# A change to a kernel

A Trainium2 kernel in raw Bass. Each change is traced through the code before it is run; then its result is given, and at the end why.

## The inputs

From the reference program:

~~~python
kernel_name = 'mk_seq_postln_d2_jaxref_r4_341c7e'
~~~

The reference program's inputs, by name, type and shape:

~~~text
L0_attn_x: float32 [4, 512, 512]
L0_attn_qk_w: float32 [512, 512]
L0_attn_vg_w: float32 [1024, 512]
L0_attn_o_w: float32 [512, 512]
L0_attn_a_w: float32 [16, 512]
L0_attn_b_w: float32 [16, 512]
L0_attn_b_bias: float32 [16]
L0_attn_beta_bias: float32 [16]
L0_attn_A_log: float32 [16]
L0_attn_dt_bias: float32 [16]
L0_attn_q_conv_w: float32 [256, 1, 4]
L0_attn_k_conv_w: float32 [256, 1, 4]
L0_attn_v_conv_w: float32 [512, 1, 4]
L0_ffn_gate_weight: float32 [8, 512]
L0_ffn_gate_up_weights: float32 [8, 704, 512]
L0_ffn_down_weights: float32 [8, 512, 352]
L0_ffn_shared_gate_up: float32 [1408, 512]
L0_ffn_shared_down: float32 [512, 704]
L1_attn_in_proj_w: float32 [2048, 512]
L1_attn_conv_w: float32 [1024, 4]
L1_attn_conv_b: float32 [1024]
L1_attn_x_proj_w: float32 [160, 1024]
L1_attn_dt_proj_w: float32 [1024, 128]
L1_attn_dt_proj_b: float32 [1024]
L1_attn_A_log: float32 [1024, 16]
L1_attn_D: float32 [1024]
L1_attn_out_proj_w: float32 [512, 1024]
L1_ffn_W_up: float32 [2048, 512]
L1_ffn_W_gate: float32 [2048, 512]
L1_ffn_W_down: float32 [512, 2048]
~~~

## The kernel

This version passes the check below. Parts that the changes do not touch are left out, as marked.

~~~python
from contextlib import ExitStack
import numpy as np
import concourse.bass as bass
from concourse import mybir
F32 = mybir.dt.float32
F32R = mybir.dt.float32r
BF16 = mybir.dt.bfloat16
U32 = mybir.dt.uint32
ALU = mybir.AluOpType
ACT = mybir.ActivationFunctionType
AX_X = mybir.AxisListType.X
ds = bass.ds
P = 128
B, T, D = 4, 512, 512
KT = D // P
NTOK = B * T
H, DK, DV = 16, 16, 32
CH = 16
NCH = T // CH
HG = 2
TL = HG * B
# ... lines 22 to 28 left out
SC = NC0 - EC
# ... lines 30 to 50 left out
def build(nc, a, out):
    ctx = ExitStack()
    with ctx:
# ... lines 54 to 60 left out
        def rview(at, size, pat=None, **kw):
            nr[0] += 1
            with nc.sbuf_tensor(f"skip{nr[0]}", [P, at], F32), nc.sbuf_tensor(f"r{nr[0]}", [P, size], F32R) as v:
                pass
            v = v[:]
# ... lines 66 to 73 stand in the diff
        hal = [rview(at, 512) for at in (45056, 45568, 38912, 39424)]
        SET_AT = (8192, 25856)
        whi = [rview(at, WALL) for at in SET_AT]
        wlo = [rview(at + WALL, WALL) for at in SET_AT]
        xbh = rview(23296, 1024, "p (u k t) -> p u k t", u=2, k=KT)
        xbl = rview(24320, 1024, "p (u k t) -> p u k t", u=2, k=KT)
        ath = rview(38912, 768, "p (u m) -> p u m", u=2)
        atl = rview(39680, 768, "p (u m) -> p u m", u=2)
        txh = rview(17664, 2048, "p (k t) -> p k t", k=KT)
# ... lines 83 to 89 left out
        ar = sb("arena", [P, 47104])
        def view(at, size, pat=None, **kw):
            v = ar[:, at:at + size]
            return v.rearrange(pat, **kw) if pat else v
        x = view(0, 8192, "p (k t) -> p k t", k=KT)
        KQ = view(0, 8192, "p (s l t) -> p s l t", s=2, l=TL)
        QT = view(8192, 4096, "p (l t) -> p l t", l=TL)
# ... lines 97 to 99 left out
        MT = view(20480, 4096, "p (l t) -> p l t", l=TL)
# ... lines 101 to 106 left out
        EX = 36864
# ... lines 108 to 115 left out
        KX = view(EX, 2048, "p (s l m) -> p s l m", s=2, l=TL)
        QX = view(EX + 2048, 2048, "p (s l m) -> p s l m", s=2, l=TL)
# ... lines 118 to 124 stand in the diff
        rinv = vtok[0:64, 2:4, 256:512]
        def gram_slot(b, n):
            if b == B - 1:
                at = qks[:, n % 4]
            else:
                at = (QT[:, B - 1], QT[:, TL - 1], KQ[:, 0, B - 1], KQ[:, 0, TL - 1])[n % 4]
            return at.rearrange("p (c m) -> p c m", c=4)
        def key_rows(b, i):
            return acc[:, i] if b == B - 1 else KQ[:, 1, i * B + B - 1]
        dec = sb("dec", [P, 4, TL * NCH])
# ... lines 135 to 143 left out
        small = sb("small", [P, 64])
# ... lines 145 to 174 left out
        psum = ctx.enter_context(nc.psum_tensor("psum", [P, 8, 512], F32))
        g_scr = scratch("g_scr", (B, P, 4 * T))
# ... lines 177 to 198 left out
        def wait(eng, name, n):
            eng.wait_ge(s[name], base.get(name, 0) + n)
        for new, old, at in (
                ("vt_mm", "gt_mm", B), ("vnt_ok", "gt_row", B), ("tp_ok", "sq_ok", B), ("s_mm", "nrm_mm", B),
                ("stt_ok", "std_ok", B), ("vd_ok", "rinv_ok", B), ("ab_in2", "xload", 64), ("ab_in3", "wload", 48),
                ("kd_in0", "m_out", 16 * B), ("kd_in1", "v_in", 256), ("dvx", "bc_mm", 4 * B),
                ("xt_mm", "conv_mm", NQKV * B), ("xt_ok", "first_ok", NQKV * B), ("rk_mm", "gt_mm", B + 2 * NCH), ("sl_ok", "gt_row", B + 2 * NCH),
# ... lines 206 to 215 stand in the diff
            renew(new, old, at)
        ring = [("r", 0, 0)]
# ... lines 218 to 226 left out
        def ring_wait(pe, *tile):
# ... lines 228 to 237 left out
            elif kind == "k":
                pe.wait_ge(s["kc_ok"], 2 * b + i + 1)
            else:
                pe.wait_ge(s["g_free"], 2 + 8 * b + (4 if kind == "v" else 0) + i + 1)
        lnsq = tmpA[:]
# ... lines 243 to 254 stand in the diff
        ha = [view(at, 512) for at in (37120, 25344, 44032, 44544)]
        XT = view(8192, 8192, "p (t c) -> p t c", t=NTOK // P)
# ... lines 257 to 260 left out
        ob = view(40448, 2048, "p (u r c) -> p u r c", u=2, r=2)
# ... lines 262 to 268 stand in the diff
        r_sum = rt[:, 128:144]
        NT = NTOK // P
        hot = view(46080, 256, "p (i t e) -> p i t e", i=2, t=NT)
        both = view(46336, 128, "p (t e) -> p t e", t=NT)
# ... lines 273 to 301 left out
        ta = view(12288, 1024, "p (s t) -> p s t", s=2)
# ... lines 303 to 319 stand in the diff
            pe.wait_ge(s["ln_sq"], q + 1)
            for k in range(KT):
                for r, t in zip(rowq, colq):
                    ins = nc.tensor.matmul(psum[r, 7, 0:P], onesd[:, 0:32], lnsq[:, k, t], start=(k == 0), stop=(k == KT - 1))
            ins.then_inc(s["ln_var"], 1)
        def root_rows_act(act, q):
            act.wait_ge(s["ln_var"], q + 1)
            nc.scalar.activation(lnstd[:, 0:P], psum[:, 7, 0:P], ACT.Sqrt, bias=epsc[:, 3:4], scale=1.0 / 256).then_inc(s["ln_std"], 1)
        def inverse_rows_dve(dve, q):
            dve.wait_ge(s["ln_std"], q + 1)
            if q:
                wait(dve, "ln_b", 4 * q)
            nc.vector.reciprocal(lnrs[:, 0:P], lnstd[:, 0:P]).then_inc(s["ln_c2"], 1)
        def spread_rows_pe(pe, q):
            pe.wait_ge(s["ln_c2"], q + 1)
            for n, r in enumerate(rowq):
                if n >= 2:
                    wait(pe, "ln_b", 4 * q + n - 1)
                nc.tensor.matmul(psum[:, 6 + n % 2, colq[n // 2]], onesd[r, :], lnrs[r, 0:P], start=True, stop=True).then_inc(s["ln_b"], 1)
        def apply_rows_dve(dve, q):
            xb = x[:, :, q * T:(q + 1) * T].rearrange("p k (h w t) -> p k h w t", h=2, w=2)
            wait(dve, "ln_b", 4 * q + 4)
            for w in range(2):
                rs = psum[:, 6 + w, 0:2 * P].rearrange("p (h t) -> p h t", h=2).unsqueeze(1).broadcast_to([P, KT, 2, P])
                ins = nc.vector.tensor_tensor(xb[:, :, :, w], xb[:, :, :, w], rs, ALU.mult)
            ins.then_inc(s["ln_done"], 1)
# ... lines 346 to 348 left out
        def square_act(act, q):
            act.wait_ge(s["ln_c"], q + 1)
            nc.scalar.activation(lnsq, x[:, :, (q % B) * T:(q % B + 1) * T], ACT.Square).then_inc(s["ln_sq"], 1)
# ... lines 352 to 357 left out
        def center_dve(dve, q):
            v = nc.vector
            xb = x[:, :, (q % B) * T:(q % B + 1) * T]
            dve.wait_ge(s["ln_mean"], q + 1)
            v.tensor_tensor(xb, xb, psum[:, 7].unsqueeze(1).broadcast_to([P, KT, T]), ALU.subtract).then_inc(s["ln_c"], 1)
# ... lines 363 to 368 left out
        def apply_scale_dve(dve, q):
            xb = x[:, :, (q % B) * T:(q % B + 1) * T]
            dve.wait_ge(s["ln_c2"], q + 1)
            nc.vector.tensor_tensor(xb, xb, lnrs.unsqueeze(1).broadcast_to([P, KT, T]), ALU.mult).then_inc(s["ln_done"], 1)
# ... lines 373 to 375 left out
        def mean_pe(pe, q):
            mm = nc.tensor.matmul
            pe.wait_ge(s["x_ok"], q + 1)
            xb = x[:, :, (q % B) * T:(q % B + 1) * T]
# ... lines 380 to 404 left out
        def moe_sync(sp):
# ... lines 406 to 425 left out
            def tokens(k):
                u = k % 2
                if k >= 2:
                    wait(sp, "bx_mm", 2 * (k - 1))
                sp.dma_start(xr[:, u], x_scr[BLK * k:BLK * k + BLK].rearrange("(r p) c -> p r c", p=P)).then_inc(s[f"xr_in{u}"], 16)
# ... lines 431 to 491 left out
        def scan_sync(sp):
# ... lines 493 to 495 left out
            def load(kind, b, i):
                n = slot_of(kind, b, i)
                sp.wait_ge(s["cw_used"], n + 1)
                src = a["inw"][:, i + 4 * (kind == "z")] if kind != "out" else a["outw"][:, i]
# ... lines 500 to 627 left out
        def moe_act(act):
# ... lines 629 to 645 left out
            def tile_out(t):
                wait(act, "xt_mm", t + 1)
                cp(XT[:, t], psum[:, 7]).then_inc(s["xt_ok"], 1)
            def hi(k, j):
# ... lines 650 to 654 left out
                if k >= 2 and j in (0, 2):
                    wait(act, ("bu_mm", None, "bd_mm")[j], 2 * (k - 1))
# ... lines 657 to 668 left out
            def act_hi(h):
                wait(act, "bt_mm", h + 1)
                if h >= 2:
                    wait(act, "bd_mm", h - 1)
                cp(ath[:, h % 2], psum[:, 7, 0:384]).then_inc(s["bah_ok"], 1)
            def rows_out(h):
                k = h // 2
                wait(act, "bd_mm", h + 1)
# ... lines 677 to 679 left out
            def scale_rows(i):
# ... lines 681 to 683 left out
                    wait(act, "ct_mm", i - 3)
                for w, o in ((0, ytk[:, t]), (1, G[b][:, t, 1])):
# ... lines 686 to 699 stand in the diff
            for h in range(NH):
                nx = h // 2 + 1
# ... lines 702 to 716 left out
            for n in range(NA, NS2):
                silu(n)
                round_h(n)
                b, part = norm_of(n)
# ... lines 721 to 728 left out
        def scan_act(act):
            act.sem_inc(s["dt_ok"], 2)
# ... lines 731 to 881 left out
            for t, part in (("dn", 0), ("gu", 2), ("gu", 3), ("dn", 1)):
                to, name, done = (tdn, "dn1", "td_in") if t == "dn" else (tgu, "gu1", "tg_in")
                act.dma_start(to[part].rearrange("p c m -> p (c m)" if t == "dn" else "p c w m -> p (c w m)"),
                              a[name][:, 4096 * part:4096 * part + 4096]).then_inc(s[f"{done}{part}"], 16)
        def weight_part_sync(sp, k):
            w, h = divmod(k // 2, 4)
            if w < 2:
# ... lines 889 to 900 stand in the diff
            def silu(n):
# ... lines 902 to 907 left out
            def round_h(n):
                act.wait_ge(s["t_act"], n + 3)
                act.wait_ge(s["t_dn"], n + 1)
                nc.scalar.copy(tah[n % 4], ta[:, n % 2]).then_inc(s["th_ok"], 1)
            def round_x(b, i):
                k = slice(2 * i, 2 * i + 2)
                nc.scalar.copy(txh[:, k], x[:, k, b * T:(b + 1) * T]).then_inc(s["xh_ok"], 1)
            act.wait_ge(s["z_ok"], NDT * B)
            act.wait_ge(s["ln_done"], 2 * B + 1)
# ... lines 917 to 938 left out
            for i in range(2):
                half = slice(256 * i, 256 * i + 256)
                act.wait_ge(s["ln_c"], q + 1 + i)
                nc.scalar.activation(lnsq[:, :, half], x[:, :, q % B * T + 256 * i:q % B * T + 256 * i + 256], ACT.Square).then_inc(s["ln_sq"], 1)
            for i in range(2):
                half = slice(256 * i, 256 * i + 256)
                act.wait_ge(s["ln_var"], q + 1 + i)
                nc.scalar.activation(lnstd[:, half], psum[:, 7 - i, 0:256], ACT.Sqrt, bias=epsc[:, 1:2]).then_inc(s["ln_std"], 1)
        def route_dve(dve, b, ch):
            v = nc.vector
            tb = slice(4 * b, 4 * b + 4)
            dve.wait_ge(s["lg_mm"], b + 1)
            ch.link(v.tensor_copy(r_lg, psum[:, 6, 0:32].rearrange("p (t e) -> p t e", t=4)))
            for t in range(4):
                ch.link(v.max(r_top[:, t], r_lg[:, t]))
                ch.link(v.max_index(r_ix[:, t], r_top[:, t], r_lg[:, t]))
            v.tensor_tensor(r_e4[:, tb], r_top, r_top[:, :, 0:1].broadcast_to([P, 4, E]), ALU.subtract).then_inc(s["rt_d"], 1)
            ch.link(v.tensor_copy(r_ixf, r_ix[:]))
            io = iota8.unsqueeze(1).broadcast_to([P, 4, E])
            for i in range(2):
                ch.link(v.tensor_tensor(hot[:, i, tb], r_ixf[:, :, i:i + 1].broadcast_to([P, 4, E]), io, ALU.is_equal))
            v.tensor_tensor(both[:, tb], hot[:, 0, tb], hot[:, 1, tb], ALU.add).then_inc(s["mk_ok"], 1)
        def route_weights_dve(dve, ch):
            v = nc.vector
            dve.wait_ge(s["rt_a"], 1)
            ch.link(v.tensor_reduce(r_sum, r_e4, AX_X, ALU.add))
            ch.link(v.reciprocal(wtop[:, 0], r_sum))
            ch.link(v.tensor_tensor(wtop[:, 1], r_e4[:, :, 1], wtop[:, 0], ALU.mult))
        def slots_dve(dve, ch):
# ... lines 968 to 989 left out
            ch.link(v.tensor_tensor(own, hot, tot_t.unsqueeze(1).broadcast_to([P, 2, NT, E]), ALU.mult))
            slotf = cum.rearrange(flat)[:, 0:2 * NT]
            ch.link(v.tensor_reduce(slotf.rearrange("p (i t) -> p i t", i=2), own, AX_X, ALU.add))
# ... lines 993 to 996 left out
            ch.link(v.tensor_reduce(eidf, past, AX_X, ALU.add))
# ... lines 998 to 1006 stand in the diff
                u = n % 4
                dve.wait_ge(s[f"f_gin{u}"], 16 * (n // 4 + 1))
                if n >= 2:
                    dve.wait_ge(s["f_u"], n - 1)
                v.tensor_copy(guh[pair(n)], gu[slot(n)]).then_inc(s["f_gh"], 1)
                dve.wait_ge(s["f_gh"], n + 1)
                v.tensor_tensor(gul[pair(n)], gu[slot(n)], guh[pair(n)].bitcast(F32), ALU.subtract).then_inc(s["f_gs"], 1)
# ... lines 1014 to 1032 left out
            def rest_x(b):
                dve.wait_ge(s["xh_ok"], b + 1)
                v.tensor_tensor(xl[b], x[:, :, b * T:(b + 1) * T], xh[b].bitcast(F32), ALU.subtract).then_inc(s["xl_ok"], 1)
            def add_shared(b):
                xb = x[:, :, b * T:(b + 1) * T]
# ... lines 1038 to 1040 left out
                v.tensor_tensor(xb, xb, psum[:, 0:4], ALU.add).then_inc(s["sx_ok" if b < B - 1 else "x_ok"], 1)
# ... lines 1042 to 1053 left out
            def act_lo(h):
                wait(dve, "bah_ok", h + 1)
                if h >= 2:
                    wait(dve, "bd_mm", h - 1)
                v.tensor_tensor(atl[:, h % 2], psum[:, 7, 0:384], ath[:, h % 2].bitcast(F32), ALU.subtract).then_inc(s["bal_ok"], 1)
            def act_b(h):
                wait(dve, "bs_ok", h + 1)
                wait(dve, "bu_mm", h + 1)
                if h >= 2:
                    wait(dve, "bt_mm", h - 1)
                v.tensor_tensor(hact[:, h % 2, 0:FE], hsil[:, h % 2], psum[:, U_BANK[h % 2], 0:FE], ALU.mult).then_inc(s["ba_ok"], 1)
            def add_routed(i):
# ... lines 1066 to 1069 left out
                wait(dve, "ct_mm", i + 1)
                last = t == 3 and b < B - 1
# ... lines 1072 to 1092 stand in the diff
                    add_shared(0)
                for j in {NA - 3: (0,), NA - 2: (1,), NA - 1: (2, 3)}.get(n, ()):
# ... lines 1095 to 1111 left out
            for n in range(NA, NS2):
# ... lines 1113 to 1124 left out
                b, part = norm_of(n)
# ... lines 1126 to 1132 left out
        def residual_dve(dve, q):
            xb = x[:, :, (q % B) * T:(q % B + 1) * T]
            dve.wait_ge(s["y_mm"], q + 1)
            nc.vector.tensor_tensor(xb, xb, psum[:, 0:4], ALU.add).then_inc(s["x_ok"], 1)
            dve.wait_ge(s["x_ok"], q + 1)
            ln_dve(dve, q)
        def residual_tile(dve, b, m):
            xb = x[:, m, b * T:(b + 1) * T]
# ... lines 1141 to 1256 left out
        def ternary_dve(dve):
# ... lines 1258 to 1280 left out
            def residual(b):
                q = 3 * B + b
                xb = x[:, :, b * T:(b + 1) * T]
# ... lines 1284 to 1322 left out
            for m in range(KT):
                xb = x[:, m, q % B * T:q % B * T + T]
# ... lines 1325 to 1327 left out
            for i in range(2):
                xb = x[:, :, q % B * T + 256 * i:q % B * T + 256 * i + 256]
                dve.wait_ge(s["ln_mean"], q + 1 + i)
                v.tensor_tensor(xb, xb, psum[:, 7 - i, 0:256].unsqueeze(1).broadcast_to([P, KT, 256]), ALU.subtract).then_inc(s["ln_c"], 1)
            for i in range(2):
                xb, half = x[:, :, q % B * T + 256 * i:q % B * T + 256 * i + 256], slice(256 * i, 256 * i + 256)
# ... lines 1334 to 1336 left out
                v.tensor_tensor(xb, xb, lnrs[:, half].unsqueeze(1).broadcast_to([P, KT, 256]), ALU.mult).then_inc(s["ln_done"], 1)
        def logits_pe(pe, b):
            pe.wait_ge(s["ln_done"], b + 1)
            if b:
                pe.wait_ge(s["rt_d"], b)
            for t in range(4):
                for k in range(KT):
                    ins = nc.tensor.matmul(psum[:, 6, t * E:(t + 1) * E], x[:, k, b * T + t * P:b * T + (t + 1) * P], gw[:, k],
                                           start=(k == 0), stop=(k == KT - 1))
            ins.then_inc(s["lg_mm"], 1)
        G_BANK, U_BANK = (4, 0), (5, 1)
        NA = 2 * SC
# ... lines 1349 to 1361 left out
        def moe_pe(pe):
# ... lines 1363 to 1399 left out
            def tile_in(t):
                if t >= NT:
                    return
                if t == 0:
                    pe.wait_ge(s["ln_done"], B)
                else:
                    wait(pe, "xt_ok", t)
                for k in range(KT):
                    ins = tr(psum[:, 7, k * P:(k + 1) * P], x[:, k, t * P:(t + 1) * P], ident)
                ins.then_inc(s["xt_mm"], 1)
# ... lines 1410 to 1447 left out
            def act_t(h):
# ... lines 1449 to 1451 left out
                else:
                    wait(pe, "pad_ok", 1)
                    wait(pe, "xt_ok", NT)
                for j in range(3):
                    ins = tr(psum[:, 7, j * P:(j + 1) * P], hact[:, h % 2, j * P:(j + 1) * P], ident)
                ins.then_inc(s["bt_mm"], 1)
            def down_b(h):
                u = h // 2 % 2
                wait(pe, "bal_ok", h + 1)
# ... lines 1461 to 1471 left out
                ins.then_inc(s["bd_mm"], 1)
            def combine_t(i):
# ... lines 1474 to 1477 left out
                if t == 0 and b:
                    pe.wait_ge(s["x_ok"], B + b)
                for k in range(KT):
                    ins = tr(psum[:, 6, k * P:(k + 1) * P], ytk[:, t, k * P:(k + 1) * P], ident)
# ... lines 1482 to 1503 stand in the diff
                if h:
# ... lines 1505 to 1512 left out
            for n in range(NA, NS2):
                b, part = norm_of(n)
# ... lines 1515 to 1528 left out
            pe.sem_inc(s["y_mm"], B)
# ... lines 1530 to 1729 left out
        def _(sp):
# ... lines 1731 to 1767 left out
            for b in range(B):
# ... lines 1769 to 1782 left out
                sp.dma_start(g_scr[b], gst.rearrange("p c t -> p (c t)")).then_inc(s["g_out"], 16)
# ... lines 1784 to 1801 left out
            sp.wait_ge(s["k_out"], 32 * B)
# ... lines 1803 to 1817 stand in the diff
            scan_sync(sp)
# ... lines 1819 to 1821 left out
        def _(pool):
# ... lines 1823 to 1826 left out
            nc.gpsimd.memset(onesd[:], 1.0 / D).then_inc(s["ini"], 1)
# ... lines 1828 to 1832 left out
            def expand(dst, src, i, done):
                l = dst.shape[1]
                nc.gpsimd.tensor_tensor(dst.rearrange("p l (h j) -> p l h j", h=8),
                                        src[:, :, ds(i * CH, CH)].unsqueeze(2).broadcast_to([P, l, 8, CH]),
                                        bmask.unsqueeze(1).unsqueeze(3).broadcast_to([P, l, 8, CH]),
                                        ALU.mult).then_inc(done, 1)
            for n in range(16 * B):
# ... lines 1840 to 1843 left out
                if n >= 4:
                    pool.wait_ge(s["g1_mm"], n - 3)
                nc.gpsimd.tensor_tensor(gram_slot(b, n).rearrange("p c (h j) -> p c h j", h=8),
                                        KQ[:, 0, l, t:t + 64].rearrange("p (c j) -> p c j", c=4).unsqueeze(2).broadcast_to([P, 4, 8, CH]),
                                        bmask.unsqueeze(1).unsqueeze(3).broadcast_to([P, 4, 8, CH]),
                                        ALU.mult).then_inc(s["kx_ok"], 1)
            pool.wait_ge(s["g1_mm"], 16 * B)
            pool.wait_ge(s["qs_ok"], NQKV * B)
            pool.wait_ge(s["t_out"], 128 * (B - 1))
# ... lines 1853 to 1866 stand in the diff
            wait(pool, "hs_ok", 1)
# ... lines 1868 to 1871 left out
            g.tensor_scalar(hsel, hsel, 0.0, 1.0 / DV, ALU.is_equal, ALU.mult).then_inc(s["hs_ok"], 1)
            g.tensor_scalar(hselT, hselT, 0.0, None, ALU.is_equal).then_inc(s["hs_ok"], 1)
# ... lines 1874 to 1878 left out
        def _(act):
            ch = Chain(act, s["ach"])
            act.wait_ge(s["ini"], 4)
            act.sem_inc(s["o_ok"], 2)
            act.wait_ge(s["consts"], 16)
            act.sem_inc(s["g_free"], 2)
# ... lines 1885 to 1888 left out
            def keys_copy(b, i):
                act.wait_ge(s["kc_mm"], 2 * b + i + 1)
                if b and b < B - 1:
                    act.wait_ge(s["k_out"], 32 * b)
                nc.scalar.copy(key_rows(b, i), psum[:, ring_bank("k", b, i)]).then_inc(s["kc_ok"], 1)
# ... lines 1894 to 1942 left out
            def chain_a(x, y, q=None, n=0):
                if x:
                    hg, i, u = x
                    act.wait_ge(s["ks_mm"], 2 * i + hg + 1)
                    nc.scalar.copy(kst[:, hg], psum[:, 6, 0:P]).then_inc(s["kst_ok"], 1)
                if y:
# ... lines 1949 to 1953 left out
                    nc.scalar.copy(stt[:, g], psum[:, 6, P:2 * P]).then_inc(s["stt_ok"], 1)
                if q is not None:
                    weight_sum_act(act, q, n)
                if x:
                    act.wait_ge(s["tr_mm"], 4 + 2 * i + hg + 1)
                    nc.scalar.copy(vnt[:, hg], psum[:, hg, 0:P]).then_inc(s["vnt_ok"], 1)
                if y:
                    act.wait_ge(s["o_mm"], 4 + 2 * k + g + 1)
# ... lines 1962 to 1970 stand in the diff
                u = i % 2
                chain_a((1, i, u), (0, i, u))
                chain_a((0, i + 1, 1 - u), (1, i, u))
            chain_a((1, NCH - 1, 1), (0, NCH - 1, 1))
            chain_a(None, (1, NCH - 1, 1))
            def o_square(b):
                if b:
                    act.wait_ge(s["ms_mm"], b)
                for j in range(KT):
                    wait(act, "o_re", 4 * b + j + 1)
                    nc.scalar.activation(osq[:, j], psum[:, 4 + j % 2], ACT.Square).then_inc(s["osq_ok"], 1)
            def o_root(b):
                if b:
                    wait(act, "ob_mm", b)
                act.wait_ge(s["ms_mm"], b + 1)
                nc.scalar.activation(ostd, psum[:, 4, 0:P], ACT.Sqrt, bias=epsc[:, 2:3]).then_inc(s["ostd_ok"], 1)
# ... lines 1987 to 2003 stand in the diff
        @block.vector
        def _(dve):
# ... lines 2006 to 2009 left out
            dve.sem_inc(s["conv_ok"], 2)
            dve.sem_inc(s["tl_ok"], 2)
            dve.sem_inc(s["bc_used"], 4)
            dve.sem_inc(s["ab_used"], 2)
            c3 = "p (c i) -> p c i"
            def gram_evict(b, k):
                n, l, at = 4 * b + k, k // 2 * B + b, slice(256 * (k % 2), 256 * (k % 2) + 256)
                dve.wait_ge(s["g1_mm"], 4 * n + 4)
                g = psum[:, n % 2].rearrange("p (c w i) -> p c w i", w=2, i=CH)
                v.tensor_tensor(MT[:, l, at].rearrange(c3, i=CH), g[:, :, 0], LTB[:, l, at].rearrange(c3, i=CH), ALU.mult)
                v.tensor_tensor(AT[:, l, at].rearrange(c3, i=CH), g[:, :, 1], LT[:, l, at].rearrange(c3, i=CH), ALU.mult
                                ).then_inc(s["g_ev"], 1)
# ... lines 2022 to 2036 left out
                    dve.sem_inc(s["pt_ok"], 1)
# ... lines 2038 to 2134 left out
            dve.wait_ge(s["t_in"], 16 * B)
            dve.wait_ge(s["g_free"], 2 + 8 * B)
            dve.wait_ge(s["kc_ok"], 2 * B)
            gcp = psum[:, 7, 0:TL * NCH].rearrange("p (l c) -> p l c", l=TL)
            bmp = psum[:, 7, TL * NCH:TL * NCH + 8]
            ch.link(v.tensor_copy(gcp, gC))
            ch.link(v.tensor_copy(bmp, bmask))
            def expand(dst, src, i, done):
                v.tensor_tensor(dst.rearrange("p l (h j) -> p l h j", h=8),
                                src[:, :, ds(i * CH, CH)].unsqueeze(2).broadcast_to([P, B, 8, CH]),
                                bmp.unsqueeze(1).unsqueeze(3).broadcast_to([P, B, 8, CH]), ALU.mult).then_inc(done, 1)
# ... lines 2146 to 2152 stand in the diff
                    ly = slice(g * B, g * B + B)
                    wait(dve, "vt_mm", 2 * k + g + 1)
                    v.tensor_tensor(Vd[:, ly], psum[:, 4 + g, P:2 * P].rearrange("p (l v) -> p l v", l=B),
                                    dcol[:, ly, ds(k, 1)].broadcast_to([P, B, DV]), ALU.mult).then_inc(s["vd_ok"], 1)
                if x:
                    hg, i, u = x
                    lx = slice(hg * B, hg * B + B)
                    dve.wait_ge(s["kst_mm"], 2 * i + hg + 1)
                    v.tensor_tensor(R[:, lx], psum[:, 4 + hg, 0:P].rearrange("p (l v) -> p l v", l=B),
                                    nbg[:, lx, ds(i, 1)].broadcast_to([P, B, DV]), ALU.mult).then_inc(s["r_ok"], 1)
                    dve.wait_ge(s["o_mm"], 4 + 2 * i + hg - 1)
                    expand(AX_[:, lx], AT[:, lx], i, s["ax_ok"])
                if y:
                    wait(dve, "dvx", 2 * k + g + 1)
                    wait(dve, "s_mm", 2 * k + g + 1)
                    v.tensor_tensor(S[:, 1 - w, ly], S[:, 1 - w, ly], psum[:, 4 + g, 2 * P:3 * P].rearrange("p (l v) -> p l v", l=B),
                                    ALU.add).then_inc(s["s_ok"], 1)
                    if more:
# ... lines 2171 to 2179 stand in the diff
                    i = 2 * half + u
                    chain_v((1, i, u), (0, i, u))
                    chain_v((0, i + 1, 1 - u), (1, i, u))
            i = NCH - 2
            chain_v((1, i, 0), (0, i, 0))
            chain_v((0, i + 1, 1), (1, i, 0))
            chain_v((1, i + 1, 1), (0, i + 1, 1), more=False)
            chain_v(None, (1, i + 1, 1), more=False)
            def times_gate(b):
                u = b % 2
                dve.wait_ge(s[f"ol_in{u}"], 16 * (b // 2 + 1))
                if b >= 2:
# ... lines 2192 to 2198 stand in the diff
            def times_inverse(b):
                dve.wait_ge(s["og_ok"], 4 * b + 4)
                wait(dve, "ob_mm", b + 1)
                for q, t in enumerate(colq):
                    o = ot[:, b % 2, :, t]
                    v.tensor_tensor(o, o, psum[:, q].rearrange("p (j t) -> p j t", j=KT), ALU.mult).then_inc(s["on2"], 1)
            scales_dve(dve, ch)
# ... lines 2206 to 2225 stand in the diff
        @block.tensor
        def _(pe):
# ... lines 2228 to 2230 left out
            pe.sem_inc(s["o_mm"], 4)
            pe.sem_inc(s["tr_mm"], 4)
            pe.sem_inc(s["cw_used"], 2)
            pe.sem_inc(s["red_mm"], 4)
            pe.sem_inc(s["t_dn"], 4)
            def keys_t(b, i):
# ... lines 2237 to 2240 left out
                ins.then_inc(s["kc_mm"], 1)
            def gram_group(b, k):
                n, l = 4 * b + k, k // 2 * B + b
                if n >= 2:
                    pe.wait_ge(s["g_ev"], n - 1)
                for j in range(4):
# ... lines 2247 to 2250 left out
                    ins.then_inc(s["g1_mm"], 1)
            for b in range(B):
                pe.wait_ge(s["xload"], 64)
                xb = xin[:, :, b * T:(b + 1) * T]
# ... lines 2255 to 2258 left out
                def gate_rows(b):
                    xb = xin[:, :, b * T:(b + 1) * T]
# ... lines 2261 to 2325 left out
            pe.wait_ge(s["g_ev"], 4 * B)
            pe.wait_ge(s["pt_ok"], B)
# ... lines 2328 to 2330 left out
            def chain_t(x, y):
# ... lines 2332 to 2338 stand in the diff
                        mm(tr[q], V[:, l, i], TX[:, u, l], start=True, stop=False)
                    pe.wait_ge(s["kx2_ok"], i + 1)
                    pe.wait_ge(s["s_ok"], 2 + 2 * i + hg - 1)
                    for l, q in heads(hg):
                        ins = mm(psum[q, 6, 0:P], S[:, u, l], KX[:, u, l], start=True, stop=True)
                    ins.then_inc(s["ks_mm"], 1)
# ... lines 2345 to 2348 left out
                if x:
                    pe.wait_ge(s["qx_ok"], i + 1)
# ... lines 2351 to 2354 left out
                    nc.tensor.transpose(psum[:, 4 + hg, 0:P], kst[:, hg], ident).then_inc(s["kst_mm"], 1)
                if y:
# ... lines 2357 to 2362 left out
                    pe.wait_ge(s["ax_ok"], 2 * k + g + 1)
# ... lines 2364 to 2382 left out
            def values_back(b, j):
# ... lines 2384 to 2392 left out
                ins.then_inc(s["o_re"], 1)
            def mean_squares(b):
                pe.wait_ge(s["osq_ok"], 4 * b + 4)
                pe.wait_ge(s["og_ok"], 4 * b + 3)
# ... lines 2397 to 2400 left out
            def spread_roots(b):
# ... lines 2402 to 2405 left out
                ins.then_inc(s["ob_mm"], 1)
            pe.wait_ge(s["o_ok"], 2 + 2 * NCH)
            pe.wait_ge(s["s_ok"], 2 + 2 * NCH)
            pe.wait_ge(s["ab_ok"], 48)
            mm(psum[:, 7, 0:48], onesd[:], small[:, 16:64], start=True, stop=True).then_inc(s["sum_mm"], 1)
            for j in range(KT):
                values_back(0, j)
            wait(pe, "hs_ok", 3)
# ... lines 2414 to 2416 left out
            for b in range(B):
                pe.wait_ge(s["on2"], 4 * (b + 1))
                if b:
                    pe.wait_ge(s["x_ok"], b)
# ... lines 2421 to 2440 stand in the diff
def kernel(**inp):
# ... lines 2442 to 2477 left out
        np.eye(P, dtype=f), selk, selkT, bones, delta, smask, bmask, dl16, iota8, convw, hp,
# ... lines 2479 to 2528 left out
~~~

## The check

Each version is built for the chip and then run in the instruction-level simulator with its race detector on. The run must end, and the outputs must be finite and agree with the reference within bounds. A version can fail by a data race, a semaphore race, a deadlock, NaN or inf, wrong values, a read of memory that it has not written, or a refusal by the build. The simulator fills memory that was never written with NaN and refuses most reads of bytes that still belong to an earlier tile.

## Change 1, to the kernel above

~~~diff
--- before.py
+++ after.py
@@ -66,8 +66,8 @@
             return v.rearrange(pat, **kw) if pat else v
         xh = [rview(at, 2048, "p (k t) -> p k t", k=KT) for at in (21248, 32000, 25856, 16896)]
         xl = [rview(at, 2048, "p (k t) -> p k t", k=KT) for at in (23296, 34048, 27904, 18944)]
-        guh = [rview(at, 2 * D) for at in (37888, 38912, 33024, 34048)]
-        gul = [rview(at, 2 * D) for at in (39936, 40960, 35072, 36096)]
+        guh = [rview(at, 2 * D) for at in (37888, 39936, 33024, 34048)]
+        gul = [rview(at, 2 * D) for at in (38912, 40960, 35072, 36096)]
         dnh = [rview(at, D) for at in (41984, 42496, 37120, 37632)]
         dnl = [rview(at, D) for at in (43008, 43520, 38144, 42496)]
         hah = [rview(at, 512) for at in (44032, 44544, 45056, 45568)]
@@ -118,7 +118,7 @@
         TX = view(EX + 4096, 2048, "p (s l m) -> p s l m", s=2, l=TL)
         AX_ = view(EX + 6144, 1024, "p (l m) -> p l m", l=TL)
         KDX = view(EX + 7168, 2048, "p (s l m) -> p s l m", s=2, l=TL)
-        absw = [view(4096 + 1024 * i, 1024, "p (c m) -> p c m", c=2) for i in range(4)]
+        absw = [view(at, 1024, "p (c m) -> p c m", c=2) for at in (4096, 5120, 46080)]
         tmpA = sb("tmpA", [P, 4, 512])
         ptmp = tmpA[:, 0:2].rearrange("p a t -> p (a t)")
         std = vtok[0:64, 0:2, 256:512]
@@ -206,10 +206,10 @@
                 ("rk_ini", "sq_ok", B + NCH), ("sh_mm", "nrm_mm", B + 2 * NCH), ("sx_ok", "std_ok", B + 2 * NCH), ("wh_ok", "rinv_ok", B + 2 * NCH),
                 ("wl_ok", "bc_mm", 4 * B + 2 * NCH), ("bx_mm", "g_mm", 8 * B), ("bxh_ok", "ab_mm", 2 * B), ("bxl_ok", "gt_a", 2 * B),
                 ("bg_mm", "gt_d", 2 * B), ("bu_mm", "qs_ok", NQKV * B), ("bs_ok", "kx_ok", 16 * B), ("ba_ok", "kx2_ok", NCH),
-                ("bt_mm", "qx_ok", NCH), ("bah_ok", "tx_ok", NCH), ("bal_ok", "ax_ok", 2 * NCH), ("bd_mm", "ks_mm", 2 * NCH),
+                ("bt_mm", "qx_ok", NCH), ("bah_ok", "tx_ok", 0), ("bal_ok", "ax_ok", 2 * NCH), ("bd_mm", "ks_mm", 2 * NCH),
                 ("bo_ok", "r_ok", 2 * NCH), ("cm_a", "tr_mm", 4 + 2 * NCH), ("cm_ok", "vn_ok", 2 * NCH), ("pad_ok", "st_mm", 2 * NCH), ("ct_mm", "kst_ok", 2 * NCH),
                 ("cx_ok", "kst_mm", 2 * NCH),
-                ("o_re", "g_ev", 4 * B), ("ob_mm", "g1_mm", 16 * B), ("ln_b", "pt_ok", B), ("hs_ok", "kc_ok", 2 * B),
+                ("pm_ok", "kc_ok", 2 * B), ("o_re", "g_ev", 4 * B), ("ob_mm", "g1_mm", 16 * B), ("ln_b", "pt_ok", B), ("hs_ok", "kc_mm", 2 * B),
                 ("w_in0", "m_in", 128 * B), ("w_in1", "t_out", 128 * B), ("xr_in0", "xload", 64 + 96),
                 ("xr_in1", "wload", 48 + 96), ("tg_in0", "ab_in0", 96), ("tg_in1", "ab_in1", 96), ("tg_in2", "v_in1", 128),
                 ("tg_in3", "o_out0", 16), ("td_in0", "o_out1", 16), ("td_in1", "o_out2", 16), ("oo_out0", "g_out", 64), ("oo_out1", "vt_out", 64)):
@@ -243,12 +243,12 @@
         lnstd = dec[:, 0:2].rearrange("p a t -> p (a t)")
         lnrs = dec[:, 2:4].rearrange("p a t -> p (a t)")
         ot = view(37888, 4096, "p (s k t) -> p s k t", s=2, k=KT)
-        gl = view(41984, 4096, "p (s k t) -> p s k t", s=2, k=KT)
+        gl = [view(at, 2048, "p (k t) -> p k t", k=KT) for at in (6144, 41984, 44032, 41984)]
         osq = view(34560, 2048, "p (k t) -> p k t", k=KT)
         ostd = view(32000, P)
         hsel = view(32128, 128, "p (j i) -> p j i", j=KT)
         hselT = view(32256, 512, "p (j m) -> p j m", j=KT)
-        wo = view(23808, 2048, "p (k m) -> p k m", k=KT)
+        wo = view(8192, 2048, "p (k m) -> p k m", k=KT)
         gu = [view(at, 2 * D) for at in (25856, 26880, 27904, 28928, 29952, 30976)]
         dn = [view(at, D) for at in (29952, 30464, 30976, 31488, 32000, 32512)]
         hs = [view(at, 512) for at in (36096, 36608, 43008, 43520)]
@@ -262,7 +262,7 @@
         G = [view(at, 4096, "p (t i c) -> p t i c", t=4, i=2) for at in (8192, 12288, 8192, 21248)]
         ytk = view(39936, 2048, "p (u c) -> p u c", u=4)
         rt = view(37632, 256)
-        r_e4 = view(33536, 128, "p (t e) -> p t e", t=NTOK // P)
+        r_e4 = dec[:, 1, 0:P].rearrange("p (t e) -> p t e", t=NTOK // P)
         r_top = rt[:, 32:64].rearrange("p (t e) -> p t e", t=4)
         r_ixf = rt[:, 64:96].rearrange("p (t e) -> p t e", t=4)
         r_lg = rt[:, 96:128].rearrange("p (t e) -> p t e", t=4)
@@ -303,17 +303,19 @@
         bc_scr = scratch("bc_scr", (B, 2 * NS, T))
         def attn_post_sync(sp):
             def gates(b):
-                if b >= 2:
-                    sp.wait_ge(s["og_ok"], 4 * (b - 1))
-                sp.dma_start(gl[:, b % 2].rearrange("p k t -> p (k t)"), g_scr[b]).then_inc(s[f"ol_in{b % 2}"], 16)
+                sp.dma_start(gl[b].rearrange("p k t -> p (k t)"), g_scr[b]).then_inc(s[f"ol_in{b % 2}"], 16)
             def tokens(b):
                 sp.dma_start(x[:, :, b * T:(b + 1) * T], a["x"][:, :, b * T:(b + 1) * T]).then_inc(s[f"o_out{b}"], 16)
-            gates(0)
             sp.dma_start(wo, a["wo"]).then_inc(s["xl_in"], 16)
-            for b in range(B):
-                if b:
-                    gates(b)
-                tokens(b)
+            gates(1)
+            sp.wait_ge(s["og_ok"], 4)
+            tokens(0)
+            gates(2)
+            tokens(1)
+            sp.wait_ge(s["og_ok"], 8)
+            gates(3)
+            tokens(2)
+            tokens(3)
         rowq = [slice(32 * q, 32 * q + 32) for q in range(4)]
         colq = [slice(P * q, P * q + P) for q in range(4)]
         def var_rows_pe(pe, q):
@@ -686,14 +688,19 @@
                     nc.scalar.activation(o, G[b][:, t, w], ACT.Identity, scale=wtop[:, w, i:i + 1]).then_inc(s["cm_a"], 1)
             for n in range(NA):
                 silu(n)
-                for t in (3 * n, 3 * n + 1):
-                    if t < NT:
+                if n == 0:
+                    root_rows_act(act, B - 1)
+                for t in (3 * n - 6, 3 * n - 5):
+                    if 0 <= t < NT:
                         tile_out(t)
                 round_h(n)
-                if 3 * n + 2 < NT:
-                    tile_out(3 * n + 2)
+                if 0 <= 3 * n - 4 < NT:
+                    tile_out(3 * n - 4)
                 if n == 2:
                     round_x(1)
+                if n == 3:
+                    act.wait_ge(s["rt_d"], B)
+                    nc.scalar.activation(r_e4, r_e4, ACT.Exp).then_inc(s["rt_a"], 1)
                 for j in {NA - 3: (0,), NA - 2: (1,), NA - 1: (2, 3)}.get(n, ()):
                     hi(0, j)
             tokens_hi(0)
@@ -889,12 +896,12 @@
                 src = a["gu1"].rearrange("p (h c w m) -> p h w c m", h=4, c=4, w=2)[:, h, w]
             else:
                 src = a["dn1"][:, 2048 * h:2048 * h + 2048].rearrange("p (c m) -> p c m", c=4)
-            sp.dma_start(absw[k % 4], src[:, 2 * (k % 2):2 * (k % 2) + 2]).then_inc(s[f"ab_in{k % 4}"], 16)
+            sp.dma_start(absw[k % 3], src[:, 2 * (k % 2):2 * (k % 2) + 2]).then_inc(s[f"ab_in{k % 4}"], 16)
         def weight_sum_act(act, q, n):
             k = n // 2
-            wait(act, f"ab_in{k}", 16 * q + 16)
-            part = absw[k][:, n % 2]
-            nc.scalar.activation(part, part, ACT.Abs, accum_out=small[:, ds(8 * q + n + 16, 1)]).then_inc(s["ab_ok"], 1)
+            wait(act, f"ab_in{k % 4}", 48 * q + 16 * (k // 4) + 16)
+            part = absw[k % 3][:, n % 2]
+            nc.scalar.activation(part, part, ACT.Abs, accum_out=small[:, ds(24 * q + n + 16, 1)]).then_inc(s["ab_ok"], 1)
         def ternary_act(act):
             act.sem_inc(s["t_s"], 1)
             act.sem_inc(s["t_up"], 1)
@@ -998,9 +1005,11 @@
             ch.link(v.tensor_scalar(eidf, eidf, float(E - 1), None, ALU.min))
             v.tensor_copy(eid_i[:], eidf).then_inc(s["sl_ok"], 1)
         def residual_only(dve, q):
-            xb = x[:, :, (q % B) * T:(q % B + 1) * T]
-            dve.wait_ge(s["y_mm"], q + 1)
-            nc.vector.tensor_tensor(xb, xb, psum[:, 0:4], ALU.add).then_inc(s["x_ok"], 1)
+            for m in range(KT):
+                xb = x[:, m, q * T:(q + 1) * T]
+                wait(dve, "pm_ok", 4 * q + m + 1)
+                ins = nc.vector.tensor_tensor(xb, xb, psum[:, m], ALU.add)
+            ins.then_inc(s["x_ok"], 1)
         def moe_dve(dve, ch):
             v = nc.vector
             def split_gu(n):
@@ -1072,21 +1081,27 @@
                 v.tensor_tensor(xt, xt, psum[:, 6].rearrange("p (k m) -> p k m", k=KT), ALU.add).then_inc(s["x_ok"] if last else s["cx_ok"], 1)
             rest_x(0)
             split_gu(0)
-            inverse_rows_dve(dve, B - 1)
             split_dn(0)
-            apply_rows_dve(dve, B - 1)
-            split_gu(1)
-            route_dve(dve, B - 1, ch)
-            route_weights_dve(dve, ch)
+            residual_only(dve, B - 1)
+            route_dve(dve, B - 2, ch)
+            center_dve(dve, B - 1)
             for n in range(NA):
-                if 0 < n < NA - 1:
+                if n + 1 < NA:
                     split_gu(n + 1)
                 gate_times_up(n)
+                if n == 0:
+                    inverse_rows_dve(dve, B - 1)
+                if n == 1:
+                    route_dve(dve, B - 1, ch)
                 if n + 1 < NA:
                     split_dn(n + 1)
                 rest(n)
                 if n == 0:
+                    apply_rows_dve(dve, B - 1)
+                if n == 2:
                     slots_dve(dve, ch)
+                if n == 5:
+                    route_weights_dve(dve, ch)
                 if n == 3:
                     rest_x(1)
                 if n == SC:
@@ -1482,22 +1497,25 @@
                 ins.then_inc(s["ct_mm"], 1)
             for n in range(NA):
                 gate_or_up(n, 0)
-                if n == 0:
+                if n == 1:
                     spread_rows_pe(pe, B - 1)
-                else:
-                    tile_in(3 * n)
-                if n == 1:
+                if n >= 2:
+                    tile_in(3 * n - 6)
+                if n == 2:
                     ranks()
                 gate_or_up(n, 1)
                 if n == 0:
+                    var_rows_pe(pe, B - 1)
+                if n == 1:
                     logits_pe(pe, B - 1)
-                    tile_in(0)
-                tile_in(3 * n + 1)
+                if n >= 2:
+                    tile_in(3 * n - 5)
                 if n == NA - 1:
                     tokens_t(0)
                 if n:
                     down(n - 1)
-                tile_in(3 * n + 2)
+                if n >= 2:
+                    tile_in(3 * n - 4)
             down(NA - 1)
             for h in range(NH):
                 gate_or_up_b(h, 0)
@@ -1803,15 +1821,16 @@
             sp.wait_ge(s["ini"], 9)
             for i in range(2):
                 keys_in(i)
-            for k in range(3):
+            for k in range(2):
                 weight_part_sync(sp, k)
             for i in range(2, NCH):
                 sp.wait_ge(s["st_mm"], 2 * i - 2)
                 keys_in(i)
-                if i + 1 < 24:
+                if i < 24:
                     if i >= 3:
                         sp.wait_ge(s["ab_ok"], 2 * (i - 2))
-                    weight_part_sync(sp, i + 1)
+                    weight_part_sync(sp, i)
+            sp.dma_start(gl[0].rearrange("p k t -> p (k t)"), g_scr[0]).then_inc(s["ol_in0"], 16)
             sp.wait_ge(s["o_ok"], 2 + 2 * NCH)
             attn_post_sync(sp)
             moe_sync(sp)
@@ -1853,14 +1872,21 @@
             pool.wait_ge(s["ab_mm"], 2 * B)
             nc.gpsimd.memset(KDX, 0.0).then_inc(s["ini"], 1)
             pool.wait_ge(s["k_out"], 32 * B)
-            with pool.Fori(0, NCH // 2) as half:
+            for i in range(2):
+                expand(KX[:, i], KQ[:, 0], i, s["kx2_ok"])
+                expand(QX[:, i], QT, i, s["qx_ok"])
+            pool.wait_ge(s["t_in"], 16 * B)
+            for i in range(2):
+                expand(TX[:, i], MT, i, s["tp_ok"])
+            with pool.Fori(1, NCH // 2) as half:
                 for u in range(2):
                     i = 2 * half + u
+                    pool.wait_ge(s["ks_mm"], 2 * i - 2)
+                    expand(KX[:, u], KQ[:, 0], i, s["kx2_ok"])
+                    pool.wait_ge(s["kst_mm"], 2 * i - 2)
+                    expand(QX[:, u], QT, i, s["qx_ok"])
                     pool.wait_ge(s["tr_mm"], 2 * i + 2)
-                    expand(KX[:, u], KQ[:, 0], i, s["kx2_ok"])
-                    expand(QX[:, u], QT, i, s["qx_ok"])
-                    pool.wait_ge(s["t_in"], 16 * B)
-                    expand(TX[:, u, B:], MT[:, B:], i, s["tp_ok"])
+                    expand(TX[:, u], MT, i, s["tp_ok"])
             pool.wait_ge(s["o_ok"], 2 + 2 * NCH)
             g = nc.gpsimd
             g.memset(epsc[:, 3:4], EPS_LN / 256).then_inc(s["hs_ok"], 1)
@@ -1962,9 +1988,9 @@
                     nc.scalar.copy(O[:, g, :, ds(k * CH, CH)],
                                    psum[:, 2 + g, 0:P].rearrange("p (h i) -> p h i", h=8)).then_inc(s["o_ok"], 1)
             chain_a((0, 0, 0), None)
-            with act.Fori(0, 6) as q:
-                for r in range(4):
-                    i, u = 4 * q + r, r % 2
+            with act.Fori(0, 2) as q:
+                for r in range(12):
+                    i, u = 12 * q + r, r % 2
                     chain_a((1, i, u), (0, i, u), q, 2 * r)
                     chain_a((0, i + 1, 1 - u), (1, i, u), q, 2 * r + 1)
             for i in range(24, NCH - 1):
@@ -1987,17 +2013,14 @@
             o_square(0)
             o_root(0)
             wait(act, "hs_ok", 1)
-            for b in range(B):
-                if b + 1 < B:
-                    o_square(b + 1)
-                    o_root(b + 1)
-                else:
-                    act.wait_ge(s["ln_done"], 1)
-                    nc.scalar.copy(xh[0], x[:, :, 0:T]).then_inc(s["xh_ok"], 1)
+            for b in range(B - 1):
+                o_square(b + 1)
+                o_root(b + 1)
                 square_act(act, b)
                 root_rows_act(act, b)
-            act.wait_ge(s["rt_d"], B)
-            nc.scalar.activation(r_e4, r_e4, ACT.Exp).then_inc(s["rt_a"], 1)
+            act.wait_ge(s["ln_done"], 1)
+            nc.scalar.copy(xh[0], x[:, :, 0:T]).then_inc(s["xh_ok"], 1)
+            square_act(act, B - 1)
             moe_act(act)
             scan_act(act)
             ternary_act(act)
@@ -2146,7 +2169,6 @@
             for hg in range(HG):
                 v.memset(S[:, 0, hg * B:hg * B + B], 0.0).then_inc(s["s_ok"], 1)
                 v.memset(S[:, 1, hg * B:hg * B + B], 0.0).then_inc(s["dvx"], 1)
-            expand(TX[:, 0, 0:B], MT[:, 0:B], 0, s["tx_ok"])
             def chain_v(x, y, more=True):
                 if y:
                     g, k, w = y
@@ -2171,9 +2193,6 @@
                         dve.wait_ge(s["s_ok"], 2 + 2 * k + g + 1)
                         v.tensor_tensor(S[:, w, ly], S[:, 1 - w, ly], gcp[:, ly, ds(k + 1, 1)].broadcast_to([P, B, DV]),
                                         ALU.mult).then_inc(s["dvx"], 1)
-                if x and hg == 1 and more:
-                    dve.wait_ge(s["tr_mm"], 4 + 2 * i - 1)
-                    expand(TX[:, 1 - u, 0:B], MT[:, 0:B], i + 1, s["tx_ok"])
             chain_v((0, 0, 0), None)
             with dve.Fori(0, NCH // 2 - 1) as half:
                 for u in range(2):
@@ -2192,7 +2211,7 @@
                     dve.wait_ge(s["y_mm"], b - 1)
                 for j in range(KT):
                     dve.wait_ge(s["osq_ok"], 4 * b + j + 1)
-                    v.tensor_tensor(ot[:, u, j], psum[:, 4 + j % 2], gl[:, u, j], ALU.mult).then_inc(s["og_ok"], 1)
+                    v.tensor_tensor(ot[:, u, j], psum[:, 4 + j % 2], gl[b][:, j], ALU.mult).then_inc(s["og_ok"], 1)
             def inverse_root(b):
                 dve.wait_ge(s["ostd_ok"], b + 1)
                 v.reciprocal(ostd, ostd).then_inc(s["orv"], 1)
@@ -2206,20 +2225,18 @@
             times_gate(0)
             inverse_root(0)
             times_inverse(0)
-            for b in range(B):
-                if b + 1 < B:
-                    times_gate(b + 1)
+            for b in range(B - 1):
+                times_gate(b + 1)
                 dve.wait_ge(s[f"o_out{b}"], 16)
                 residual_only(dve, b)
-                if b + 1 < B:
-                    inverse_root(b + 1)
+                inverse_root(b + 1)
+                center_dve(dve, b)
+                times_inverse(b + 1)
                 if b:
                     route_dve(dve, b - 1, ch)
-                center_dve(dve, b)
-                if b + 1 < B:
-                    times_inverse(b + 1)
-                    inverse_rows_dve(dve, b)
-                    apply_rows_dve(dve, b)
+                inverse_rows_dve(dve, b)
+                apply_rows_dve(dve, b)
+            dve.wait_ge(s[f"o_out{B - 1}"], 16)
             moe_dve(dve, ch)
             scan_dve(dve)
             ternary_dve(dve)
@@ -2332,7 +2349,7 @@
                 if x:
                     hg, i, u = x
                     tr = psum[:, hg, 0:P]
-                    wait(pe, ("tx_ok", "tp_ok")[hg], i + 1)
+                    wait(pe, "tp_ok", i + 1)
                     if i:
                         wait(pe, "vnt_ok", 2 * i + hg - 1)
                     for l, q in heads(hg):
@@ -2421,20 +2438,23 @@
                 for m in range(KT):
                     for k in range(KT):
                         ins = mm(psum[:, m], wo[:, k, m * P:(m + 1) * P], ot[:, b % 2, k], start=(k == 0), stop=(k == KT - 1))
+                    ins.then_inc(s["pm_ok"], 1)
                     if m == 0 and b:
                         spread_rows_pe(pe, b - 1)
                     if m in (1, 2) and b + 1 < B:
                         values_back(b + 1, 2 * m - 2)
                         values_back(b + 1, 2 * m - 1)
-                ins.then_inc(s["y_mm"], 1)
+                pe.sem_inc(s["y_mm"], 1)
                 if b + 1 < B:
                     mean_squares(b + 1)
-                if b:
+                else:
                     logits_pe(pe, b - 1)
                 mean_pe(pe, b)
                 if b + 1 < B:
                     spread_roots(b + 1)
-                var_rows_pe(pe, b)
+                    if b:
+                        logits_pe(pe, b - 1)
+                    var_rows_pe(pe, b)
             moe_pe(pe)
             scan_pe(pe)
             ternary_pe(pe)
~~~

### Trace

1. Inventory in diff order.
- guh/gul: addresses 38912 and 39936 exchanged.
- absw: three slots at 4096, 5120, 46080.
- renew: bah_ok base 0; pm_ok on kc_ok; hs_ok on kc_mm.
- gl: four tiles at 6144, 41984, 44032, 41984. wo moves to 8192. r_e4 moves to dec[:,1,0:128].
- attn_post_sync: new gate/token order.
- moe_act, moe_dve, moe_pe: last-batch LN and routing slide into the shared loop; tiles are delayed by two trips.
- Weight sums: period 12, columns 24q+n+16.
- residual_only: per-bank waits on pm_ok.
- SP loop: prefetch of 2, then an early gl[0] load.
- Pool: builds all of TX, with split waits. DVE loses its TX expands.
- Post-attention loops on ACT, DVE and PE are reordered.

2. Weight ring. SP loads parts 0 and 1, part 2 at i=2, part 3 at i=3 after `ab_ok` >= 2. Part i reuses part i-3's slot, finished at 2(i-2), exactly the wait. Part 23 waits for 42. ACT: q=1, r=11 is part 23, slot 2 and ab_in3, target 48+32+16=96. Since 12 divides by 3 and by 4, both sides agree. Columns run 16..63, matching `small[:, 16:64]`. Six loads of 16 give 96, the base of tg_in0. Parts k and k+4 never fly together, as k+4 waits for k+1's use. Slot 46080..47104 ends at the arena end, above KDX (44032..46080). Older users of those bytes are in left-out lines.

3. Does split Pool waiting protect KX, QX, TX? At i=2: `ks_mm` >= 2 means both heads of i=0 read KX. `kst_mm` >= 2 comes after the printed `qx_ok` wait of that step; the QX matmuls themselves are left out. `tr_mm` >= 6 is 4+2, both heads of i=0. At i=31: 60, 60, 64. TX reads MT after `t_in` 16B. tp_ok still counts NCH, so rk_ini's base holds. PE now needs only tp_ok.

4. Removed DVE wait on `tr_mm`: did it guard R? R for (i+1, head 0) is written after `kst_mm` of that step, which PE issues in a chain_t call after the y part of (i, 0). The Trainium skill's TensorE page states that matmuls complete in program order, so R's reader has ended. AX_ keeps its `o_mm` wait.

5. Renewed names. kc_ok reached 2B before the scan (DVE waits for it), and pm_ok then climbs 4 per batch to 16. kc_mm ends at 2B before Pool's hs_ok, which follows `o_ok`. tx_ok has no printed incrementer left, so base 0 for bah_ok fits.

6. gl and x. gl[0] is 6144..8192, in the old absw slots 2 and 3, apart from 4096..6144. x's k=3 plane covers it, so tokens(0) must follow the gate product: `sp.wait_ge(s["og_ok"], 4)` does that. gl[1] sits on TX/AX_ bytes, after all o_ok. gl[2] sits on KDX: og_ok 4 implies values_back, which PE issued after s_ok 2+2NCH, hence after the last state matmul. gl[3] reuses gl[1] after og_ok 8. ol_in0 goes 16, 32 with the first consumer finished between. The early gl[0] load needs g_out complete. That wait would be in left-out lines; not guessed.

7. wo at 8192..10240 covers QT. Pool's last QX and its consumers precede o_ok. The next printed writer is XT[:,0] in tile_out(0), behind PE's tile_in at n=2, after every projection. Leaving 23808 frees xl[0] (23296..25344), now written before the last residual.

8. `pe.sem_inc(s["y_mm"], 1)` is not tied to matmul completion. Can DVE overwrite ot early? times_gate(2) writes ot[0], but residual_only(0) already waited for pm_ok 4; times_gate(3) follows pm_ok 8. pm_ok rides on each bank's last matmul, so the weak count carries nothing on DVE. No other y_mm reader in this phase is printed.

9. PSUM in the loop. residual m reads bank m while PE writes m+1 or higher. spread_roots on banks 0..3 follows mean_pe, which waits x_ok. Bank 6: logits(b-1) waits ln_done b (apply finished); spread_rows(b) waits ln_c2 b+1, and DVE runs route(b-1) before inverse_rows(b). Bank 7: center(b) reads before ln_sq, then var, root, ln_c2, spread.

10. Is there a cycle? b=0: DVE residual(0), inverse_root(1), center(0), times_inverse(1) (PE spread_roots(1) after mean(0)), inverse_rows(0), then apply(0), needing spread_rows(0) in PE's trip 1. That needs on2=8, already given. Trip b=2 has the same form: on2=16 precedes apply(2). At b=3 PE does logits(2) (ln_done 3, rt_d 2), then mean(3) on x_ok 4; DVE's rest_x(0) and splits before it need only ACT and DMA.

11. MoE entry. guh[0]/gul[0] are 37888..39936, which is ot[0], finished at pm_ok 12; pair 1 is ot[1], after pm_ok 16. This is why the addresses were exchanged. n=0: PE gate, up, var(3); ACT silu(0), root(3); DVE product, inverse(3), rest(0), apply(3), waiting for PE's spread at n=1. That spread follows gate(1,0), whose split was already done. n=1: logits(3), then DVE route(3). n=2: ranks after mk_ok; tile_in(0) on ln_done 4.

12. r_e4 is lnstd columns 256..383; the row root uses 0..127 and lnrs is dec[:,2:4]. ACT's Exp at n=3 waits rt_d 4, route_weights at n=5 waits rt_a. The next full-width lnstd use is not in the printed n < NA code.

13. Do all 16 tiles come? Tile 15 = 3n-6 at n=7, so NA >= 8 is needed. rest_x(1) at DVE n=3 must precede gate_or_up(SC), so the passing code implies SC >= 4 and NA >= 8. ACT tile_out matches PE: (0,1,2) at n=2. At n=NA-3, hi(0,0) writes a set that may be at 8192, over XT; if NA is 8 that is n=5 with tiles 12..15 outstanding. hi's waits and SC are left out, so this stays open.

14. Weighing. Every printed count, bank and overlap closes. The riskiest new access is x over gl[0], closed by `og_ok` 4. What remains is hidden: hi against delayed XT (hang or race if NA is 8), and g_out before the early load. The forecast is a pass, with some reserve.

Verdict before the run: it passes the check (chance of passing: 68 in 100).

### Result

The version passed the check. It also gave the right result on a Trainium2 chip.

## Why change 1 passed

A near version read memory that it had not written, or went out of bounds:

~~~text
RuntimeError: Attempt to read data for sbuf tensor arena (id: 118) accessed memory that's potentially conflicting with
  - r2 (line 63, 
~~~

From that version to this one:

~~~diff
--- before.py
+++ after.py
@@ -263,5 +263,5 @@
         ytk = view(39936, 2048, "p (u c) -> p u c", u=4)
         rt = view(37632, 256)
-        r_e4 = view(33536, 128, "p (t e) -> p t e", t=NTOK // P)
+        r_e4 = dec[:, 1, 0:P].rearrange("p (t e) -> p t e", t=NTOK // P)
         r_top = rt[:, 32:64].rearrange("p (t e) -> p t e", t=4)
         r_ixf = rt[:, 64:96].rearrange("p (t e) -> p t e", t=4)
~~~

The easiest place to break is `r_e4`, which now lives much longer. Before, `route_dve(dve, B - 1, ch)`, the Exp and `route_weights_dve(dve, ch)` all stood ahead of the MoE loops. Now routing is at n = 1, the Exp at n = 3 and the weights at n = 5, while ACT runs `round_x(1)` at n = 2.

The old place `view(33536, 128, ...)` spans 33536 to 33664, inside `xh[1]`, whose view at 32000 with size 2048 ends at 34048. `xh[1]` is the second printed rview, so likely the message's `r2`. The near version, differing only in this line, was refused for an arena read that conflicts with `r2`. The reading instruction is not named. Likely it is the Exp or the later reduce, after `round_x(1)` had put rounded tokens over the exponents; the body of that helper in `moe_act` is not printed.

`r_e4 = dec[:, 1, 0:P]` removes the overlap. It is columns 256 to 383 of `lnstd`; the row root writes only `lnstd[:, 0:P]`, and `lnrs` is `dec[:, 2:4]`.

The deciding rule comes from the message and the printed addresses: a value must not be read where another live tile has been written. The passing kernel's old address was protected by finishing routing first.

The trace in hindsight. Step 12 comes closest to deciding: its columns 256 to 383, 0 to 127 and the separate `lnrs` recount correctly. It closes the new address but never names `xh[1]`, 32000 to 34048, as what the old address would have hit, and step 14 ranks `gl[0]` as riskiest instead. The central risk was therefore only half reasoned. Step 13's bound on `NA` rests on an inference about `SC`, whose definition is not fully printed; the ordering of `hi` against the delayed `XT` and the wait on `g_out` before the early `gl[0]` load rest on left-out lines. The simulator pass shows no failure from either in this version, and the chip run gave the right result.

To carry over. When a change delays the last reads of a small scratch view past other stages, intersect its address range with every tile those stages write, including views of another dtype over the same bytes, and check the new home in the same way.
